# Route-table PSUM staging moved from the transpose bank to the rank bank, with its schedule and waits, and a new bank order for the last expert slots

A Trainium2 kernel in raw Bass, reviewed for correctness before it was run.

## The reference

~~~python
import numpy as np
import jax
import jax.numpy as jnp
def _softmax(x, axis=-1):
    return jax.nn.softmax(x, axis=axis)
def _gelu(x):
    return jax.nn.gelu(x, approximate=True)
def _silu(x):
    return jax.nn.silu(x)
def _sigmoid(x):
    return jax.nn.sigmoid(x)
def _layernorm(x, axis=-1, eps=1e-05):
    m = jnp.mean(x, axis=axis, keepdims=True)
    v = jnp.var(x, axis=axis, keepdims=True)
    return (x - m) / jnp.sqrt(v + eps)
def _scatter_add(tgt, idx, src, axis=0):
    return tgt.at[idx].add(src)
def _segment_sum(src, seg, n):
    return jax.ops.segment_sum(src, seg, n)
kernel_name = 'mk_adj_ffn_d1_adj_r2_c386f8'
def setup_inputs(seed: int=0):
    np.random.seed(seed)
    _w = jnp.asarray
    def _rec_inputs():
        import jax
        import jax.numpy as jnp
        _gk = jax.random.key(seed)
        x = -0.0002928 + 1 * jax.random.normal(jax.random.fold_in(_gk, 1), (64, 128, 128), jnp.float32)
        _a = jax.random.bernoulli(jax.random.fold_in(_gk, 2), 0.015625, (64, 128, 128))
        _a = jnp.logical_or(_a, jnp.swapaxes(_a, -1, -2))
        _a = jnp.logical_or(_a, jnp.eye(128, dtype=bool))
        adj = _a.astype(jnp.int32)
        return (x, adj)
    x, adj = _rec_inputs()
    def _L0_gnn_setup():
        import jax, jax.numpy as jnp
        import numpy as np
        OUT = 128
        NUM_LAYERS = 3
        def _gru_cell(inp, h, w_ih, w_hh, b_ih, b_hh):
            gi = inp @ w_ih.T + b_ih
            gh = h @ w_hh.T + b_hh
            i_r, i_z, i_n = jnp.split(gi, 3, axis=-1)
            h_r, h_z, h_n = jnp.split(gh, 3, axis=-1)
            r = jax.nn.sigmoid(i_r + h_r)
            z = jax.nn.sigmoid(i_z + h_z)
            n = jnp.tanh(i_n + r * h_n)
            return (1.0 - z) * n + z * h
        key = jax.random.key(seed)
        ks = jax.random.split(key, 8)
        B, N, D = (32, 256, 128)
        x = jax.random.normal(ks[0], (B, N, D), dtype=jnp.float32)
        adj = jax.random.randint(ks[1], (B, N, N), 0, 2, dtype=jnp.int32)
        s = 1.0 / np.sqrt(OUT)
        weight = jax.random.uniform(ks[2], (NUM_LAYERS, OUT, OUT), jnp.float32, -s, s)
        w_ih = jax.random.uniform(ks[3], (3 * OUT, OUT), jnp.float32, -s, s)
        w_hh = jax.random.uniform(ks[4], (3 * OUT, OUT), jnp.float32, -s, s)
        b_ih = jax.random.uniform(ks[5], (3 * OUT,), jnp.float32, -s, s)
        b_hh = jax.random.uniform(ks[6], (3 * OUT,), jnp.float32, -s, s)
        return {'x': x, 'adj': adj, 'weight': weight, 'w_ih': w_ih, 'w_hh': w_hh, 'b_ih': b_ih, 'b_hh': b_hh}
    _L0_gnn_all = _L0_gnn_setup()
    _L0_gnn_in = {k: v for k, v in _L0_gnn_all.items() if k in ('weight', 'w_ih', 'w_hh', 'b_ih', 'b_hh')}
    del _L0_gnn_all
    def _L0_ffn_setup():
        import jax, jax.numpy as jnp
        import numpy as np
        C = 128
        HID = 512
        E = 8
        TEMP = 1.0
        key = jax.random.key(seed)
        ks = jax.random.split(key, 7)
        x = jax.random.normal(ks[0], (8, 8192, C), dtype=jnp.float32)
        W1 = jax.random.normal(ks[1], (C, HID), dtype=jnp.float32) * 0.02
        b1 = jnp.zeros((HID,), dtype=jnp.float32)
        Wg = jax.random.normal(ks[2], (HID, E), dtype=jnp.float32) * 0.02
        bg = jnp.zeros((E,), dtype=jnp.float32)
        Wd = jax.random.normal(ks[3], (E, HID, C), dtype=jnp.float32) * 0.02
        bd = jnp.zeros((E, C), dtype=jnp.float32)
        return {'x': x, 'W1': W1, 'b1': b1, 'Wg': Wg, 'bg': bg, 'Wd': Wd, 'bd': bd}
    _L0_ffn_all = _L0_ffn_setup()
    _L0_ffn_in = {k: v for k, v in _L0_ffn_all.items() if k in ('W1', 'b1', 'Wg', 'bg', 'Wd', 'bd')}
    del _L0_ffn_all
    return {'x': x, 'adj': adj, 'L0_gnn_weight': _L0_gnn_in['weight'], 'L0_gnn_w_ih': _L0_gnn_in['w_ih'], 'L0_gnn_w_hh': _L0_gnn_in['w_hh'], 'L0_gnn_b_ih': _L0_gnn_in['b_ih'], 'L0_gnn_b_hh': _L0_gnn_in['b_hh'], 'L0_ffn_W1': _L0_ffn_in['W1'], 'L0_ffn_b1': _L0_ffn_in['b1'], 'L0_ffn_Wg': _L0_ffn_in['Wg'], 'L0_ffn_bg': _L0_ffn_in['bg'], 'L0_ffn_Wd': _L0_ffn_in['Wd'], 'L0_ffn_bd': _L0_ffn_in['bd']}
def reference(x, adj, L0_gnn_weight, L0_gnn_w_ih, L0_gnn_w_hh, L0_gnn_b_ih, L0_gnn_b_hh, L0_ffn_W1, L0_ffn_b1, L0_ffn_Wg, L0_ffn_bg, L0_ffn_Wd, L0_ffn_bd):
    import jax
    import jax.numpy as jnp
    def _L0_gnn_ref(x, adj, weight, w_ih, w_hh, b_ih, b_hh):
        import jax, jax.numpy as jnp
        import numpy as np
        OUT = 128
        NUM_LAYERS = 3
        def _gru_cell(inp, h, w_ih, w_hh, b_ih, b_hh):
            gi = inp @ w_ih.T + b_ih
            gh = h @ w_hh.T + b_hh
            i_r, i_z, i_n = jnp.split(gi, 3, axis=-1)
            h_r, h_z, h_n = jnp.split(gh, 3, axis=-1)
            r = jax.nn.sigmoid(i_r + h_r)
            z = jax.nn.sigmoid(i_z + h_z)
            n = jnp.tanh(i_n + r * h_n)
            return (1.0 - z) * n + z * h
        A = (adj != 0).astype(x.dtype)
        h = x
        L = weight.shape[0]
        for i in range(L):
            m = jnp.einsum('bnd,de->bne', h, weight[i])
            aggr = jnp.einsum('bst,bsd->btd', A, m)
            h = _gru_cell(aggr, h, w_ih, w_hh, b_ih, b_hh)
        return h
    def _L0_ffn_ref(x, W1, b1, Wg, bg, Wd, bd):
        import jax, jax.numpy as jnp
        import numpy as np
        C = 128
        HID = 512
        E = 8
        TEMP = 1.0
        orig_shape = x.shape
        xf = x.reshape(-1, orig_shape[-1])
        H = jax.nn.gelu(xf @ W1 + b1, approximate=False)
        probs = jax.nn.softmax((H @ Wg + bg) / TEMP, axis=-1)
        assign = jnp.argmax(probs, axis=-1)
        out = jnp.zeros_like(xf)
        for e in range(Wd.shape[0]):
            y = H @ Wd[e] + bd[e]
            sel = (assign == e)[:, None]
            out = out + jnp.where(sel, probs[:, e:e + 1] * y, 0.0)
        return out.reshape(orig_shape)
    x = x + _L0_gnn_ref(_layernorm(x, axis=-1), adj, L0_gnn_weight, L0_gnn_w_ih, L0_gnn_w_hh, L0_gnn_b_ih, L0_gnn_b_hh)
    x = x + _L0_ffn_ref(_layernorm(x, axis=-1), L0_ffn_W1, L0_ffn_b1, L0_ffn_Wg, L0_ffn_bg, L0_ffn_Wd, L0_ffn_bd)
    return x
_drawn_inputs = setup_inputs
def setup_inputs(seed=0):
    import zlib
    import numpy as np
    out = dict(_drawn_inputs(seed))
    spreads = {'L0_ffn_b1': (0.0, 0.8), 'L0_ffn_bg': (0.0, 0.5), 'L0_ffn_bd': (0.0, 0.681)}
    factors = {'L0_ffn_W1': 5.896, 'L0_ffn_Wg': 5.659, 'L0_ffn_Wd': 7.728}
    for name, (base, spread) in spreads.items():
        noise = np.random.default_rng([zlib.crc32(name.encode()), seed]).standard_normal(out[name].shape)
        drawn = base * np.exp(spread * noise) if base else spread * noise
        out[name] = jnp.asarray(drawn.astype(out[name].dtype))
    for name, factor in factors.items():
        out[name] = (out[name] * factor).astype(out[name].dtype)
    return out
~~~

## The kernel before

This version passed the check below.

Parts that the change does not touch are left out, as marked.

~~~python
import concourse.bass as bass
from concourse import mybir
from contextlib import ExitStack
fp32 = mybir.dt.float32
f32r = mybir.dt.float32r
bf16 = mybir.dt.bfloat16
i32 = mybir.dt.int32
u32 = mybir.dt.uint32
ALU = mybir.AluOpType
ACT = mybir.ActivationFunctionType
AX = mybir.AxisListType
P = 128
GR = 4
NT = GR * P
LAYERS = 3
QUAD = 4
UNITS = QUAD * LAYERS
def build(nc, x, adj, W, w_ih, w_hh, b_ih, b_hh, W1, b1, Wg, bg, Wd, bd, out):
    GRAPHS = x.shape[0]
    GROUPS = GRAPHS // GR
    QUADS = GROUPS // QUAD
    TOK = GRAPHS * P
    HID = W1.shape[1]
    KC = HID // P
    CT = P // KC
    E = Wd.shape[0]
    EPS = 1e-5
    REGION = TOK + P
    ROW = P + 4
    MEAN, RSTD, PROB, TOKEN = P, P + 1, P + 2, P + 3
    SLOTS = (TOK + E * (P - 1)) // P
    SGROUPS = -(-SLOTS // GR)
    FINE = SGROUPS - 3
    RING = 6
    NOBODY = 1 << 20
    EARLY = 8
    ACT_ROWS = 3
    EARLY_SG = (EARLY * GR - E + 1) // GR
    EARLY_SLOTS = EARLY_SG * GR
    LATE_SLOTS = SLOTS - EARLY_SLOTS
    h_out = out.rearrange("a n c -> (a n) c")
    sorted_rows = nc.dram_tensor("sorted_rows", ((E + 1) * REGION, ROW), fp32).ap()
    ctx = ExitStack()
    with ctx:
        def sb(name, shape, dt=fp32):
            return ctx.enter_context(nc.sbuf_tensor(name, shape, dt))
        def sem(name):
            return ctx.enter_context(nc.semaphore(name))
        ident = sb("ident", [P, P])
        half = sb("half", [P, QUAD * GR])
        before = sb("before", [P, P], bf16)
# ... lines 52 to 69 left out
        A = sb("A", [P, QUAD, NT], f32r)
# ... lines 71 to 105 left out
        first_used = sb("first_used", [P, 1])
        tab = sb("tab", [P, 3])
        tables = sb("tables", [1, 3, P], i32)
        row_tab, wd_tab, bd_tab = (tables[:, k, :] for k in range(3))
        pad_tab = sb("pad_tab", [1, E], i32)
        padrow = sb("padrow", [P, ROW])
        adj_f = adj_i[:, :, :].rearrange("p g n -> p (g n)").bitcast(fp32)
        HT = adj_f[:, 0:2 * KC * NT].rearrange("p (b k n) -> p b k n", b=2, k=KC)
        rows = adj_f[:, 2 * KC * NT:2 * KC * NT + RING * GR * ROW].rearrange(
            "p (b s r) -> p b s r", b=RING, s=GR)
        home = sb("home", [P, SGROUPS, GR], u32)
        yb = r_sb[:, :, :].rearrange("p b (s c) -> p b s c", s=GR)
        yo = cand[:, :, :].rearrange("p b (s c) -> p b s c", s=GR)
        bank = [ctx.enter_context(nc.psum_tensor(f"bank{i}", [P, NT], fp32)) for i in range(8)]
        pR, pZ, pGH, pGI, pAG, pT, pF, pX = bank
        WF = (pGI, pF, pX)
        LG = (pX, pAG)
        hh_in, ih_in, wl_in = sem("hh_in"), sem("ih_in"), sem("wl_in")
        ffn_in = sem("ffn_in")
        padded = sem("padded")
        b_in = sem("b_in")
        x_in, adj_in = [sem("x_in"), sem("x_in_odd")], [sem("adj_in"), sem("adj_in_odd")]
        passed = sem("passed")
        blank_ok = sem("blank_ok")
        c_id, c_msk, c_gp, c_dv = sem("c_id"), sem("c_msk"), sem("c_gp"), sem("c_dv")
        hh_tr, ih_tr, wl_tr, wt_sb, wf_ps = (sem(n) for n in ("hh_tr", "ih_tr", "wl_tr", "wt_sb", "wf_ps"))
        whi_done, wlo_done = sem("whi_done"), sem("wlo_done")
        w1_hi_done, w1_lo_done = sem("w1_hi_done"), sem("w1_lo_done")
        hh_ps, r_ps, z_ps, in_ps, ag_ps, t_ps, f_ps = (
            sem(n) for n in ("hh_ps", "r_ps", "z_ps", "in_ps", "ag_ps", "t_ps", "f_ps"))
        aghi_ok, r_ok, z_ok, n_ok, hnhi_ok, hthi_ok, h0_ok, h0hi_ok, x0hi_ok = (
            sem(n) for n in ("aghi_ok", "r_ok", "z_ok", "n_ok", "hnhi_ok", "hthi_ok", "h0_ok", "h0hi_ok", "x0hi_ok"))
        aglo_ok, h_ok, hnlo_ok, h0lo_ok, rhn_ok, cand_ok, x1_ok, adj_ok = (
# ... lines 139 to 141 left out
        diff_ok, zd_ok, htlo_ok, x0lo_ok, x0lo_first = (
            sem(n) for n in ("diff_ok", "zd_ok", "htlo_ok", "x0lo_ok", "x0lo_first"))
        g_bn, g_mv, g_rstd, g_xn, g_t, g_xhi, g_xlo, g_w1, g_h, g_lg, g_lgT = (
            sem("g_" + n) for n in ("bn", "mv", "rstd", "xn", "t", "xhi", "xlo", "w1", "h", "lg", "lgT"))
        g_dve, g_sh, g_oh, g_th, g_rk, g_prob, g_pos, g_out, g_pdve, g_place, g_base = (
# ... lines 147 to 149 left out
        g_early, g_late = g_out, sem("g_out_late")
        tb, t_ch, tab_ps, tab_ok, pad_ok = sem("tb"), sem("t_ch"), sem("tab_ps"), sem("tab_ok"), sem("pad_ok")
        t_made, t_ends, t_zero, t_used, t_late = (sem("t_" + n) for n in ("made", "ends", "zero", "used", "late"))
        e_in, e_xn, e_t, e_xhi, e_xlo, e_w1, e_h, e_y, e_yb, e_yo, e_out = (
            sem("e_" + n) for n in ("in", "xn", "t", "xhi", "xlo", "w1", "h", "y", "yb", "yo", "out"))
        e_home = sem("e_home")
# ... lines 156 to 167 left out
        UN = UNITS * QUADS
        KINDS = {"all": (0, 1, 2), "first": (0,), "later": (1, 2), "inner": (0, 1), "last": (2,)}
# ... lines 170 to 181 left out
        def ahead(s):
            return (3, 3, 2, 1, 3) if s < 3 else (9, 8, 5, 2, 2)
        STATS, SCALE, NORMAL, SPLIT, EDGES = range(5)
        EARLY_STATS = GROUPS - QUAD
        GATE_STATS = 3 + UNITS
        def before_gate(g):
            return GATE_STATS + (g // QUAD) * UNITS + (g % QUAD) * 2
        FIRST_STEPS = 3
        RETIRE = (6, 12)
        DVE_LOW = (0, 2)
        ACT_UNITS = 2
        FFN_WEIGHTS = UN - 9
        GATE_ROWS = UN - 7
# ... lines 195 to 198 left out
        FFN_LOADS = 16 * 6
# ... lines 200 to 207 left out
        def _(sp):
# ... lines 209 to 235 left out
            def load_rows(sg):
# ... lines 237 to 239 left out
                for j in range(slots(sg)):
                    sp.dma_start(rows[:, sg % RING, j, :], in_four(sorted_rows[bass.ds(start[j], P), :])).then_inc(
                        e_in[sg % RING], 16)
            sp.wait_ge(tab_ok, 1)
            sp.wait_ge(g_early, EARLY * GR * 16)
            for sg in range(RING):
                load_rows(sg)
# ... lines 247 to 250 left out
            for sg in range(RING, EARLY_SG):
                load_rows(sg)
            sp.wait_ge(tab_ok, 2)
            sp.wait_ge(g_late, (GROUPS - EARLY) * GR * 16)
            sp.wait_ge(pad_ok, (E + 1) * 16)
            for sg in range(EARLY_SG, SGROUPS):
# ... lines 257 to 260 left out
        def _(pool):
            nc.gpsimd.memset(ident[:], 0.0).then_inc(c_id, 1)
            nc.gpsimd.memset(ones[:], 1.0).then_inc(c_msk, 1)
            nc.gpsimd.memset(wg_sb[:], 0.0).then_inc(padded, 1)
# ... lines 265 to 333 left out
            def row_scales(batch):
# ... lines 335 to 343 left out
                nc.gpsimd.tensor_tensor(gshift[:, which], gshift[:, which], var, ALU.mult).then_inc(g_shift, 1)
            def gate_step(s):
                g = s - 3
                if s == 3:
                    row_scales(QUADS - 1)
                if inside(g, GROUPS):
# ... lines 350 to 354 left out
                    for j in range(GR):
                        nc.gpsimd.indirect_dma_start(
                            out=sorted_rows, out_offset=bass.IndirectOffsetOnAxis(ap=pos[:, g, j:j + 1], axis=0),
                            in_=xrow[:, g * GR + j, :], in_offset=None).then_inc(g_early if g < EARLY else g_late, 16)
            def step(s):
                if inside(s - 1, SGROUPS):
# ... lines 361 to 386 left out
        def _(pe):
# ... lines 388 to 391 left out
            def weight_turned(k, o, done):
                for j in range(3):
                    last = nc.tensor.transpose(o[:, j * P:(j + 1) * P], wraw[:, 3 * k + j, :], ident[:])
                last.then_inc(done, 1)
            def fused(l):
                nc.tensor.matmul(WF[l][:, 0:3 * P], wT[:, 3 + l, :], wT[:, 0:3, :].rearrange("p g e -> p (g e)"),
                                 start=True, stop=True).then_inc(wf_ps, 1)
            def unit_turned(u):
                if layer(u) == 0:
                    hold(pe, xn_ok, made("first", u))
                    src = xn
                else:
                    hold(pe, h_ok, made("all", u - 4))
                    src = hT
                hold(pe, h0_ok, made("first", u - 1))
                for j in range(GR):
                    last = nc.tensor.transpose(pT[:, j * P:(j + 1) * P], src[:, u % QUAD, j * P:(j + 1) * P], ident[:])
                last.then_inc(t_ps, 1)
            def neighbours(u):
                if layer(u) == 0:
                    hold(pe, adj_ok, made("first", u))
                    hold(pe, x0hi_ok, made("first", u))
                    if u in DVE_LOW:
                        pe.wait_ge(x0lo_first, DVE_LOW.index(u) + 1)
                    else:
                        pe.wait_ge(x0lo_ok, made("first", u) - sum(v < u for v in DVE_LOW))
                else:
                    hold(pe, hnhi_ok, made("later", u))
                    hold(pe, hnlo_ok, made("later", u))
                for j in range(GR):
                    c = slice(j * P, (j + 1) * P)
                    nc.tensor.matmul(pAG[:, c], hn_hi[:, u % 2, c], A[:, u % QUAD, c], start=True, stop=False)
                    last = nc.tensor.matmul(pAG[:, c], hn_lo[:, u % 2, c], A[:, u % QUAD, c], start=False, stop=True)
                last.then_inc(ag_ps, 1)
            def rehearse(count):
                for _ in range(count):
                    nc.tensor.matmul(pAG[:], blank[:, 0:P], blank[:], start=True, stop=True)
            def opening():
                pe.wait_ge(blank_ok, 1)
# ... lines 431 to 445 left out
            def step_gnn(s):
                g, b = s % QUAD, s % 2
                if exists(s):
                    if layer(s) == 0:
                        hold(pe, h0hi_ok, made("first", s))
                        hold(pe, h0lo_ok, made("first", s))
                    else:
                        hold(pe, hthi_ok, made("inner", s - 4))
                        hold(pe, htlo_ok, made("inner", s - 4))
# ... lines 455 to 461 left out
                if exists(u) and layer(u) == LAYERS - 1:
                    hold(pe, h_ok, made("all", u))
                    hold(pe, x1_ok, made("last", u - 1))
                    for j in range(GR):
                        last = nc.tensor.transpose(pF[:, j * P:(j + 1) * P], hT[:, u % QUAD, j * P:(j + 1) * P], ident[:])
                    last.then_inc(f_ps, 1)
                u = s + 1
# ... lines 469 to 483 left out
                            hold(pe, cand_ok, made("all", s - 1))
                        w = slice(k * P, (k + 1) * P)
                        three(o[:], wf_hi[:, layer(s), w], wf_lo[:, layer(s), w], ag_hi[:, b, :], ag_lo[:, b, :],
                              start=(k == 2), stop=True).then_inc(done, 1)
                if s < FIRST_STEPS:
                    unit_turned(u)
                if s == 0:
                    fused(1)
                    fused(2)
                if exists(u):
                    neighbours(u)
            def turned(g):
                pe.wait_ge(g_xn_act, g + 1)
                if g >= ACT_ROWS:
                    pe.wait_ge(g_xn, g - ACT_ROWS + 1)
                if g == EARLY + 5:
                    pe.wait_ge(tab_ok, 1)
                hold(pe, g_xlo, g)
                for j in range(GR):
                    last = nc.tensor.transpose(pT[:, j * P:(j + 1) * P], xn[:, g % 4, j * P:(j + 1) * P], ident[:])
                last.then_inc(g_t, 1)
            HB = (pR, pZ, pGH, pGI)
            def hidden(xb, chunks, done, n=NT):
                for k in chunks:
                    w = slice(k * P, (k + 1) * P)
                    three(HB[k][:, 0:n], w1_hi[:, w], w1_lo[:, w], hT_hi[:, xb, 0:n], hT_lo[:, xb, 0:n],
                          start=True, stop=True).then_inc(done, 1)
            def gate_step(s):
                if inside(s + 1, GROUPS):
                    turned(s + 1)
                if s + 1 == GROUPS:
                    hold(pe, g_xlo, GROUPS)
                    turned_rows(0)
                if s == GROUPS:
                    rows_ready(0)
                    pe.wait_ge(g_h, GROUPS * KC - 2)
                    hidden(0, (0, 1), e_w1)
                    turned_rows(1)
                if inside(s, GROUPS):
                    if s == 0:
                        pe.wait_ge(w1_hi_done, 1)
                        pe.wait_ge(w1_lo_done, 1)
                        for read in (r_ok, z_ok, rhn_ok, cand_ok):
                            pe.wait_ge(read, UN)
                    pe.wait_ge(g_xhi, s + 1)
                    pe.wait_ge(g_xlo, s + 1)
                    hold(pe, g_h, s * KC - 2)
                    hidden(s % 2, (0, 1), g_w1)
                if inside(s - 1, GROUPS):
# ... lines 533 to 536 left out
                    for k in range(KC):
                        quarter = HT[:, (s - 1) % 2, k, :].rearrange("p (g q t) -> p q g t", g=GR, q=P // CT)
                        for q in range(P // CT):
                            last = nc.tensor.matmul(LG[(s - 1) % 2][q * CT:(q + 1) * CT, 0:P], wg_sb[:, k, :], quarter[:, q, :, :],
                                                    start=(k == 0), stop=(k == KC - 1), tile_position=(0, q * CT))
                    last.then_inc(g_lg, 1)
# ... lines 543 to 548 left out
                if inside(s - 2, GROUPS):
                    b = (s - 2) % 2
                    if s == 2:
                        pe.wait_ge(c_msk, 3)
                        pe.wait_ge(x1_ok, GROUPS)
                    pe.wait_ge(g_oh, s - 1)
                    hold(pe, g_pos, s - 2)
                    nc.tensor.matmul(pF[:, 0:(GR + 1) * E], before[:], oh[:, b, :, :].rearrange("p g e -> p (g e)"),
                                     start=True, stop=False)
                    for j in range(1, GR + 1):
                        last = nc.tensor.matmul(pF[:, j * E:(GR + 1) * E], ones[:],
                                                oh[:, b, 0:GR + 1 - j, :].rearrange("p g e -> p (g e)"),
                                                start=False, stop=(j == GR))
                    last.then_inc(g_rk, 1)
            def table(n):
                pe.wait_ge(t_made, n * 3)
                if n == 1:
                    pe.wait_ge(g_xlo, EARLY + 5)
                else:
                    pe.wait_ge(e_xlo, 4)
                for k in range(3):
                    last = nc.tensor.matmul(pT[0:1, k * P:(k + 1) * P], tab[:, k:k + 1], ident[:],
                                            start=True, stop=True)
                last.then_inc(tab_ps, 1)
            def rows_ready(sg):
                pe.wait_ge(e_xhi, sg + 1)
                pe.wait_ge(e_xlo, sg + 1)
                hold(pe, e_h, sg * KC)
            def turned_rows(sg):
                pe.wait_ge(e_xn, sg * GR + slots(sg))
                if sg == 4:
                    pe.wait_ge(tab_ok, 2)
                for j in range(slots(sg)):
                    last = nc.tensor.transpose(pT[:, j * P:(j + 1) * P], xn[:, sg % 2, j * P:(j + 1) * P], ident[:])
                last.then_inc(e_t, 1)
            held = []
            def weights_at(sg):
                if sg == 0:
                    pe.wait_ge(tab_ok, 1)
                if sg == EARLY_SG:
                    pe.wait_ge(tab_ok, 2)
                return places(mybir.EngineType.PE, wd_tab, sg, (E - 1) * KC * P)
            def expert(sg, j, o, at):
                for k in range(KC):
                    last = nc.tensor.matmul(o, HT[:, sg % 2, k, j * P:(j + 1) * P], wd_sb[:, bass.ds(at + k * P, P)],
                                            start=(k == 0), stop=(k == KC - 1))
                return last
            def slot_alone(sg, j, at):
                n = sg * GR + j
                hold(pe, e_yb, n - 2 if n >= FINE * GR + 3 else FINE * GR)
                expert(sg, j, YB[(n - FINE * GR) % 3][:, 0:P], at[j]).then_inc(e_y, 1)
            YB = (pF, pX, pAG)
            def step(s):
                if inside(s, SGROUPS):
                    rows_ready(s)
                    hidden(s % 2, (0, 1), e_w1)
                    at = weights_at(s - 1)
                    hidden(s % 2, (2, 3), e_w1)
                    if s == SGROUPS - 2:
                        held.append(weights_at(s))
                if inside(s + 1, SGROUPS):
                    turned_rows(s + 1)
                if inside(s - 1, SGROUPS):
                    o = (pX, pAG)[(s - 1) % 2]
                    if s - 1 < 2:
                        pe.wait_ge(g_lgT, GROUPS - 1 + (s - 1))
                    pe.wait_ge(e_h, s * KC)
                    if s - 1 < FINE:
                        hold(pe, e_yb, (s - 2) * GR)
                        for j in range(GR):
                            last = expert(s - 1, j, o[:, j * P:(j + 1) * P], at[j])
                        last.then_inc(e_y, GR)
                    else:
                        for j in range(GR):
                            slot_alone(s - 1, j, at)
# ... lines 624 to 629 left out
                at_two = weights_at(two)
                slot_alone(one, 1, at_one)
                hidden(two % 2, (1, 2), e_w1, cols(two))
                slot_alone(one, 2, at_one)
                hidden(two % 2, (3,), e_w1, cols(two))
                slot_alone(one, 3, at_one)
                pe.wait_ge(e_h, SGROUPS * KC)
                for j in range(slots(two)):
                    slot_alone(two, j, at_two)
            opening()
            for s in range(UN):
                step_gnn(s)
            for s in range(3):
                step_gnn(UN + s)
                gate_step(s)
            for s in range(3, EARLY + 4):
                gate_step(s)
            table(1)
            for s in range(EARLY + 4, GROUPS + 1):
                gate_step(s)
            step(1)
            gate_step(GROUPS + 1)
            step(2)
            table(2)
            for s in range(3, SGROUPS - 1):
                step(s)
            last_rows()
        @block.scalar
        def _(act):
            act.dma_start(wraw[:, 0:3, :], w_ih.rearrange("(g p) e -> p g e", p=P)).then_inc(ih_in, 16)
            act.dma_start(wraw[:, 6:9, :], W.rearrange("l d e -> d l e")).then_inc(wl_in, 16)
            act.dma_start(bi[:], b_ih.rearrange("(k p) -> p k", p=P), allow_slow_non_contiguous=True).then_inc(b_in, 16)
            act.dma_start(bh[:], b_hh.rearrange("(k p) -> p k", p=P), allow_slow_non_contiguous=True).then_inc(b_in, 16)
            def fused_high(l):
                act.wait_ge(wf_ps, l + 1)
                nc.scalar.activation(wf_hi[:, l, :], WF[l][:, 0:3 * P], ACT.Copy).then_inc(whi_done, 1)
            def opening():
# ... lines 667 to 675 left out
                act.wait_ge(t_ps, 1)
                nc.scalar.activation(hT_hi[:, 0, :], pT[:], ACT.Copy).then_inc(h0hi_ok, 1)
                fused_high(0)
                act.wait_ge(h0lo_ok, 1)
                nc.scalar.activation(hT[:, 0, :], pT[:], ACT.Copy).then_inc(h0_ok, 1)
            def new_state(u):
                hold(act, cand_ok, made("all", u))
# ... lines 683 to 700 left out
            def rows_turned_high(u):
                hold(act, t_ps, made("all", u))
                nc.scalar.activation(hT_hi[:, u % QUAD, :], pT[:], ACT.Copy).then_inc(h0hi_ok, 1)
            def reset(u):
                hold(act, r_ps, made("all", u))
# ... lines 706 to 709 left out
            def step_gnn(s):
                b, u = s % 2, s + 1
                if exists(s):
                    hold(act, ag_ps, made("all", s))
                    nc.scalar.activation(ag_hi[:, b, :], pAG[:], ACT.Copy).then_inc(aghi_ok, 1)
                if exists(s - 1):
                    new_state(s - 1)
# ... lines 717 to 733 left out
                if exists(u) and s >= FIRST_STEPS:
                    if layer(u) == 0:
                        rows_turned_high(u)
                    else:
                        hold(act, t_ps, made("all", u))
                        nc.scalar.activation(hn_hi[:, u % 2, :], pT[:], ACT.Copy).then_inc(hnhi_ok, 1)
                if u == UN:
                    turned_high(0)
# ... lines 742 to 744 left out
                if first(u):
                    act.wait_ge(h0lo_ok, made("first", u))
                    nc.scalar.activation(hT[:, u % QUAD, :], pT[:], ACT.Copy).then_inc(h0_ok, 1)
                if s == 0:
                    fused_high(1)
# ... lines 750 to 759 left out
            def turned_high(g):
                act.wait_ge(g_t, g + 1)
                nc.scalar.activation(hT_hi[:, g % 2, :], pT[:], ACT.Copy).then_inc(g_xhi, 1)
            def gelus(hb, s, chunks, ready, done, n=NT):
                for k in chunks:
                    hold(act, ready, s * KC + k + 1)
                    nc.scalar.activation(HT[:, hb, k, 0:n], HB[k][:, 0:n], ACT.Gelu, bias=b1c[:, k:k + 1]).then_inc(done, 1)
            HB = (pR, pZ, pGH, pGI)
            def gate_step(s):
                if s > 0 and inside(s + 1, GROUPS):
                    turned_high(s + 1)
# ... lines 771 to 792 left out
            def expert_high(sg):
                n = cols(sg)
                act.wait_ge(e_t, sg + 1)
                nc.scalar.activation(hT_hi[:, sg % 2, 0:n], pT[:, 0:n], ACT.Copy).then_inc(e_xhi, 1)
            def step(s):
                hold(act, e_y, (s - 1) * GR)
# ... lines 799 to 809 left out
        def _(dve):
# ... lines 811 to 845 left out
            def turned_low(g):
                dve.wait_ge(g_xhi, g + 1)
                tt(hT_lo[:, g % 2, :], pT[:], hT_hi[:, g % 2, :].bitcast(fp32), ALU.subtract).then_inc(g_xlo, 1)
            def adjacency(u):
                dve.wait_ge(adj_in[group(u) % 2], (group(u) // 2 + 1) * 16)
                ts(A[:, u % QUAD, :].rearrange("p (g n) -> p g n", g=GR),
                   adj_i[:, graph0(u):graph0(u) + GR, :], 0, None, ALU.not_equal).then_inc(adj_ok, 1)
            def first_rows_low(u):
                dve.wait_ge(h0hi_ok, made("first", u))
                tt(hT_lo[:, u % QUAD, :], pT[:], hT_hi[:, u % QUAD, :].bitcast(fp32), ALU.subtract).then_inc(h0lo_ok, 1)
            def fused_low(l):
                dve.wait_ge(whi_done, l + 2)
# ... lines 858 to 900 left out
            def neighbours_low(u):
                hold(dve, aghi_ok, made("all", u))
                tt(ag_lo[:, u % 2, :], pAG[:], ag_hi[:, u % 2, :].bitcast(fp32), ALU.subtract).then_inc(aglo_ok, 1)
            def reset(u):
                hold(dve, r_ok, made("all", u))
# ... lines 906 to 918 left out
            def step_gnn(s):
                look = ahead(s)
                measured, edges = s + look[STATS], s + look[EDGES]
                def residual(u):
                    hold(dve, f_ps, made("last", u))
                    gx = xres[:, graph0(u):graph0(u) + GR, :]
                    tt(gx, pF[:].rearrange("p (g n) -> p g n", g=GR), gx, ALU.add).then_inc(x1_ok, 1)
                def rows_low(u):
                    if layer(u) == 0:
                        hold(dve, h0hi_ok, made("first", u))
                        tt(hT_lo[:, u % QUAD, :], pT[:], hT_hi[:, u % QUAD, :].bitcast(fp32), ALU.subtract).then_inc(h0lo_ok, 1)
                    else:
                        hold(dve, hnhi_ok, made("later", u))
                        tt(hn_lo[:, u % 2, :], pT[:], hn_hi[:, u % 2, :].bitcast(fp32), ALU.subtract).then_inc(hnlo_ok, 1)
                if exists(s):
                    neighbours_low(s)
# ... lines 935 to 979 left out
            ROUTE, PLACE, SOFT = 3, 3, 4
            def gate_step(s):
# ... lines 982 to 1005 left out
                if place:
                    dve.wait_ge(g_rk, s - 2)
                    tt(rk[:, d, :, :], pF[:, 0:GR * E].rearrange("p (g e) -> p g e", g=GR),
                       base[:].unsqueeze(1).to_broadcast([P, GR, E]), ALU.add).then_inc(g_place, 1)
                if route and place:
# ... lines 1011 to 1021 left out
                if place:
                    dve.wait_ge(g_place, m + 1)
                    tt(base[:], pF[:, GR * E:(GR + 1) * E], base[:], ALU.add).then_inc(g_base, 1)
                    tt(rk[:, d, :, :], rk[:, d, :, :], oh[:, d, 0:GR, :], ALU.mult).then_inc(g_place, 1)
                if stat:
# ... lines 1027 to 1034 left out
                    gate_stats(measured, 2)
                if route:
                    dve.wait_ge(g_dve, n + 2)
                    red(mv8[:, b, :], mt[:, b, :, :], AX.X, ALU.max).then_inc(g_dve, 1)
                if place:
                    dve.wait_ge(g_place, m + 3)
                    nc.vector.tensor_copy(pos[:, s - 3, :], posf[:, d, :]).then_inc(g_pos, 1)
                if stat:
                    gate_stats(measured, 3).then_inc(g_bn, 1)
                if route:
                    dve.wait_ge(g_dve, n + 3)
                    tt(oh[:, b, 0:GR, :], mt[:, b, :, :], mv8[:, b, :].unsqueeze(2).to_broadcast([P, GR, E]),
                       ALU.is_equal).then_inc(g_oh, 1)
                if stat:
                    gate_moments(measured)
                if turn:
                    turned_low(s + 1)
                if s + 1 in (GROUPS, GROUPS + 1):
                    split_rows(s + 1 - GROUPS)
                if s == EARLY + 3:
                    full_blocks_placed()
                if route:
                    dve.wait_ge(g_th, s - 1)
                    ts(den[:, b, :, :], th[:, b, :, :], -1.0, 1.0, ALU.mult, ALU.add).then_inc(g_pdve, 1)
                if norm:
                    dve.wait_ge(g_rstd, (s + 3) // QUAD + 1)
                    gate_normal(s + 3, 2)
                if route:
                    dve.wait_ge(g_pdve, k + 1)
                    nc.vector.reciprocal(num[:, b, :, :], den[:, b, :, :]).then_inc(g_pdve, 1)
                if norm:
                    gate_normal(s + 3, 3).then_inc(g_xn, 1)
                if route:
                    dve.wait_ge(g_pdve, k + 2)
                    stt(ex[:, b, :, :], th[:, b, :, :], 1.0, num[:, b, :, :], ALU.add, ALU.mult).then_inc(g_pdve, 1)
                if route:
                    dve.wait_ge(g_pdve, k + 3)
                    red(ssum[:, b, :], ex[:, b, :, :], AX.X, ALU.add).then_inc(g_pdve, 1)
                if route:
                    dve.wait_ge(g_pdve, k + 4)
                    nc.vector.reciprocal(xrow[:, (s - 2) * GR:(s - 1) * GR, PROB], ssum[:, b, :]).then_inc(g_prob, 1)
                if place:
                    dve.wait_ge(g_base, s - 2)
            def tabled(first, count, nth):
                dve.wait_ge(tab_ps, nth)
                nc.vector.tensor_copy(tables[:, :, first:first + count],
                                      pT[0:1, 0:3 * P].rearrange("o (k p) -> o k p", k=3)[:, :, 0:count]).then_inc(tab_ok, 1)
            def full_blocks_counted():
                tt(nf[:], base[:], ecap[:], ALU.subtract).then_inc(t_ch, 1)
                dve.wait_ge(t_ch, 3)
                nc.vector.tensor_copy(ni[:], nf[:]).then_inc(t_ch, 1)
                dve.wait_ge(t_ch, 4)
                ts(ni[:], ni[:], 7, None, ALU.arith_shift_right).then_inc(t_ch, 1)
                dve.wait_ge(t_ch, 5)
                nc.vector.tensor_copy(nblk[:], ni[:]).then_inc(t_ch, 1)
                dve.wait_ge(t_ch, 6)
                tt(cumt[:], tri[:], nblk[:].unsqueeze(1).to_broadcast([P, E, E]), ALU.mult).then_inc(t_ch, 1)
                ts(skip[:], nblk[:], float(-P), float(REGION), ALU.mult, ALU.add).then_inc(t_ch, 1)
                dve.wait_ge(t_ch, 8)
                red(cum[:], cumt[:], AX.X, ALU.add).then_inc(t_ch, 1)
                dve.wait_ge(t_ch, 9)
                ts(le[:], cum[:], slot[:, 0:1], None, ALU.is_le).then_inc(t_ch, 1)
                tt(room[:], nblk[:], cum[:], ALU.subtract).then_inc(t_ch, 1)
            def full_blocks_placed():
# ... lines 1099 to 1102 left out
                red(rsum[:], cum[:], AX.X, ALU.add).then_inc(t_ch, 1)
                ts(tab[:, 1:2], esum[:], float(E - 1), float(KC * P), ALU.min, ALU.mult).then_inc(t_made, 1)
                ts(tab[:, 2:3], esum[:], float(E - 1), float(P), ALU.min, ALU.mult).then_inc(t_made, 1)
                dve.wait_ge(t_ch, 14)
                stt(rsum[:], slot[:], float(P), rsum[:], ALU.mult, ALU.add).then_inc(t_ch, 1)
                dve.wait_ge(t_ch, 15)
                ts(tab[:, 0:1], rsum[:], float(E * REGION), None, ALU.min).then_inc(t_made, 1)
                ts(room[:], room[:], float(EARLY_SLOTS), 0.0, ALU.add, ALU.max).then_inc(t_used, 1)
                dve.wait_ge(t_used, 1)
                dve.wait_ge(t_zero, 1)
# ... lines 1113 to 1118 left out
            def rest():
# ... lines 1120 to 1142 left out
                red(rsum[:], cum[:], AX.X, ALU.add).then_inc(t_late, 1)
                ts(tab[:, 1:2], esum[:], float(E - 1), float(KC * P), ALU.min, ALU.mult).then_inc(t_made, 1)
                ts(tab[:, 2:3], esum[:], float(E - 1), float(P), ALU.min, ALU.mult).then_inc(t_made, 1)
                dve.wait_ge(t_late, 13)
                stt(rsum[:], slot[:], float(P), rsum[:], ALU.mult, ALU.add).then_inc(t_late, 1)
                dve.wait_ge(t_late, 14)
                ts(tab[:, 0:1], rsum[:], first_used[:, 0:1], float(E * REGION), ALU.add, ALU.min).then_inc(t_made, 1)
            def split_rows(sg):
                n = cols(sg)
                dve.wait_ge(e_xhi, sg + 1)
                tt(hT_lo[:, sg % 2, 0:n], pT[:, 0:n], hT_hi[:, sg % 2, 0:n].bitcast(fp32), ALU.subtract).then_inc(e_xlo, 1)
            def rows_normal(sg):
                b, r = sg % 2, sg % RING
# ... lines 1156 to 1161 left out
            def step(s):
                fine = s - 1 >= FINE
                if inside(s + 1, SGROUPS) and not fine:
                    split_rows(s + 1)
                if inside(s + 2, SGROUPS):
                    rows_normal(s + 2)
                if inside(s - 1, SGROUPS):
                    b, r = (s - 1) % 2, (s - 1) % RING
                    o = (pX, pAG)[b]
                    if s >= 3:
                        dve.wait_ge(e_out[b], landed(s - 3, 2))
                    if s - 1 == 0:
                        dve.wait_ge(tab_ok, 1)
                    if s - 1 == EARLY_SG:
                        dve.wait_ge(tab_ok, 2)
                    at = places(mybir.EngineType.DVE, bd_tab, s - 1, (E - 1) * P)
                    nc.vector.tensor_copy(home[:, s - 1, 0:slots(s - 1)], rows[:, r, 0:slots(s - 1), TOKEN]).then_inc(e_home, 1)
# ... lines 1179 to 1183 left out
                    if fine:
                        for j in range(slots(s - 1)):
                            n = (s - 1) * GR + j
                            dve.wait_ge(e_y, n + 1)
                            product(j, YB[(n - FINE * GR) % 3][:, 0:P]).then_inc(e_yb, 1)
                            dve.wait_ge(e_yb, n + 1)
                            result(j).then_inc(e_yo, 1)
                            if j == 0 and inside(s + 1, SGROUPS):
                                split_rows(s + 1)
                    else:
                        dve.wait_ge(e_y, s * GR)
                        for j in range(GR):
                            last = product(j, o[:, j * P:(j + 1) * P])
                        last.then_inc(e_yb, GR)
                        dve.wait_ge(e_yb, s * GR)
                        for j in range(GR):
                            last = result(j)
                        last.then_inc(e_yo, GR)
            YB = (pF, pX, pAG)
            opening()
            for s in range(FIRST_STEPS):
                first_step(s)
            for s in range(FIRST_STEPS, UN):
                step_gnn(s)
            for s in range(3):
                step_gnn(UN + s)
                gate_step(s)
            for s in range(3, EARLY + 3):
                gate_step(s)
            full_blocks_counted()
            gate_step(EARLY + 3)
            tabled(0, EARLY_SLOTS, 1)
            for s in range(EARLY + 4, GROUPS - 1):
                gate_step(s)
            rows_normal(0)
            gate_step(GROUPS - 1)
            rows_normal(1)
            gate_step(GROUPS)
            rows_normal(2)
            gate_step(GROUPS + 1)
            step(1)
            gate_step(GROUPS + 2)
            rest()
            step(2)
            tabled(EARLY_SLOTS, LATE_SLOTS, 2)
            for s in range(3, SGROUPS + 1):
                step(s)
_INS = ['x', 'adj', 'L0_gnn_weight', 'L0_gnn_w_ih', 'L0_gnn_w_hh', 'L0_gnn_b_ih', 'L0_gnn_b_hh',
        'L0_ffn_W1', 'L0_ffn_b1', 'L0_ffn_Wg', 'L0_ffn_bg', 'L0_ffn_Wd', 'L0_ffn_bd']
def kernel(**inputs):
# ... lines 1234 to 1239 left out
    for name in _INS:
        a = _np.ascontiguousarray(inputs[name])
        arrays[f"in_{name}_dram"] = a
        args.append(nc.dram_tensor(f"in_{name}_dram", a.shape, _mybir.dt.from_np(a.dtype), kind="ExternalInput").ap())
    shape = inputs['x'].shape
    args.append(nc.dram_tensor("out_0_dram", shape, _mybir.dt.float32, kind="ExternalOutput").ap())
# ... lines 1246 to 1249 left out
~~~

## The change

The two small table transposes stop borrowing `pT`, so the row transposes of the gate and expert phases need no longer wait for the table copy. They land in unused columns of the rank bank, `TAB = pF[0:1, P:4 * P]`, and the first table moves inside gate step 12 on both PE and DVE. The last single-slot expert products rotate through `(pF, pAG, pX)`, so the first two can start before the previous group has been fully read.

~~~diff
--- before.py
+++ after.py
@@ -119,8 +119,9 @@
         bank = [ctx.enter_context(nc.psum_tensor(f"bank{i}", [P, NT], fp32)) for i in range(8)]
         pR, pZ, pGH, pGI, pAG, pT, pF, pX = bank
         WF = (pGI, pF, pX)
         LG = (pX, pAG)
+        TAB = pF[0:1, P:4 * P]
         hh_in, ih_in, wl_in = sem("hh_in"), sem("ih_in"), sem("wl_in")
         ffn_in = sem("ffn_in")
         padded = sem("padded")
         b_in = sem("b_in")
@@ -495,10 +496,8 @@
             def turned(g):
                 pe.wait_ge(g_xn_act, g + 1)
                 if g >= ACT_ROWS:
                     pe.wait_ge(g_xn, g - ACT_ROWS + 1)
-                if g == EARLY + 5:
-                    pe.wait_ge(tab_ok, 1)
                 hold(pe, g_xlo, g)
                 for j in range(GR):
                     last = nc.tensor.transpose(pT[:, j * P:(j + 1) * P], xn[:, g % 4, j * P:(j + 1) * P], ident[:])
                 last.then_inc(g_t, 1)
@@ -510,8 +509,10 @@
                           start=True, stop=True).then_inc(done, 1)
             def gate_step(s):
                 if inside(s + 1, GROUPS):
                     turned(s + 1)
+                if s == EARLY + 4:
+                    table(1)
                 if s + 1 == GROUPS:
                     hold(pe, g_xlo, GROUPS)
                     turned_rows(0)
                 if s == GROUPS:
@@ -561,24 +562,19 @@
                                                 start=False, stop=(j == GR))
                     last.then_inc(g_rk, 1)
             def table(n):
                 pe.wait_ge(t_made, n * 3)
-                if n == 1:
-                    pe.wait_ge(g_xlo, EARLY + 5)
-                else:
-                    pe.wait_ge(e_xlo, 4)
+                hold(pe, tab_ok, n - 1)
                 for k in range(3):
-                    last = nc.tensor.matmul(pT[0:1, k * P:(k + 1) * P], tab[:, k:k + 1], ident[:],
+                    last = nc.tensor.matmul(TAB[:, k * P:(k + 1) * P], tab[:, k:k + 1], ident[:],
                                             start=True, stop=True)
                 last.then_inc(tab_ps, 1)
             def rows_ready(sg):
                 pe.wait_ge(e_xhi, sg + 1)
                 pe.wait_ge(e_xlo, sg + 1)
                 hold(pe, e_h, sg * KC)
             def turned_rows(sg):
                 pe.wait_ge(e_xn, sg * GR + slots(sg))
-                if sg == 4:
-                    pe.wait_ge(tab_ok, 2)
                 for j in range(slots(sg)):
                     last = nc.tensor.transpose(pT[:, j * P:(j + 1) * P], xn[:, sg % 2, j * P:(j + 1) * P], ident[:])
                 last.then_inc(e_t, 1)
             held = []
@@ -594,11 +590,12 @@
                                             start=(k == 0), stop=(k == KC - 1))
                 return last
             def slot_alone(sg, j, at):
                 n = sg * GR + j
-                hold(pe, e_yb, n - 2 if n >= FINE * GR + 3 else FINE * GR)
+                k = n - FINE * GR
+                hold(pe, e_yb, n - 2 if k >= 3 else (0, (FINE - 1) * GR, FINE * GR)[k])
                 expert(sg, j, YB[(n - FINE * GR) % 3][:, 0:P], at[j]).then_inc(e_y, 1)
-            YB = (pF, pX, pAG)
+            YB = (pF, pAG, pX)
             def step(s):
                 if inside(s, SGROUPS):
                     rows_ready(s)
                     hidden(s % 2, (0, 1), e_w1)
@@ -641,12 +638,9 @@
                 step_gnn(s)
             for s in range(3):
                 step_gnn(UN + s)
                 gate_step(s)
-            for s in range(3, EARLY + 4):
-                gate_step(s)
-            table(1)
-            for s in range(EARLY + 4, GROUPS + 1):
+            for s in range(3, GROUPS + 1):
                 gate_step(s)
             step(1)
             gate_step(GROUPS + 1)
             step(2)
@@ -1046,8 +1040,10 @@
                     tt(oh[:, b, 0:GR, :], mt[:, b, :, :], mv8[:, b, :].unsqueeze(2).to_broadcast([P, GR, E]),
                        ALU.is_equal).then_inc(g_oh, 1)
                 if stat:
                     gate_moments(measured)
+                if s == EARLY + 4:
+                    tabled(0, EARLY_SLOTS, 1)
                 if turn:
                     turned_low(s + 1)
                 if s + 1 in (GROUPS, GROUPS + 1):
                     split_rows(s + 1 - GROUPS)
@@ -1077,9 +1073,9 @@
                     dve.wait_ge(g_base, s - 2)
             def tabled(first, count, nth):
                 dve.wait_ge(tab_ps, nth)
                 nc.vector.tensor_copy(tables[:, :, first:first + count],
-                                      pT[0:1, 0:3 * P].rearrange("o (k p) -> o k p", k=3)[:, :, 0:count]).then_inc(tab_ok, 1)
+                                      TAB.rearrange("o (k p) -> o k p", k=3)[:, :, 0:count]).then_inc(tab_ok, 1)
             def full_blocks_counted():
                 tt(nf[:], base[:], ecap[:], ALU.subtract).then_inc(t_ch, 1)
                 dve.wait_ge(t_ch, 3)
                 nc.vector.tensor_copy(ni[:], nf[:]).then_inc(t_ch, 1)
@@ -1198,9 +1194,9 @@
                         dve.wait_ge(e_yb, s * GR)
                         for j in range(GR):
                             last = result(j)
                         last.then_inc(e_yo, GR)
-            YB = (pF, pX, pAG)
+            YB = (pF, pAG, pX)
             opening()
             for s in range(FIRST_STEPS):
                 first_step(s)
             for s in range(FIRST_STEPS, UN):
@@ -1211,9 +1207,8 @@
             for s in range(3, EARLY + 3):
                 gate_step(s)
             full_blocks_counted()
             gate_step(EARLY + 3)
-            tabled(0, EARLY_SLOTS, 1)
             for s in range(EARLY + 4, GROUPS - 1):
                 gate_step(s)
             rows_normal(0)
             gate_step(GROUPS - 1)
~~~

## The check

The check is the build for the chip, then a run in the instruction-level simulator with its race detector on. The run must end, and the outputs must be finite and agree with the reference within bounds. The ways it can end:

A. it passes
B. a data race: two accesses to the same memory (SBUF, PSUM or DRAM) that nothing orders, a PSUM bank conflict among them
C. a semaphore race: a wait that different increments can meet, or an increment or clear that is not ordered with a wait and can change what the wait sees
D. deadlock or hang: instructions wait on each other for ever, whether the build finds the cycle, the simulator stops, or the run times out
E. NaN or inf turns up in an output or on the way
F. wrong values: finite, but they differ from the reference by more than the check allows
G. a read of memory that was never written or still holds another tile's data, or an access out of bounds
H. the build refuses the kernel: no space, an operand or instruction that the hardware rules do not allow, or a check of the builder such as low-precision accumulation
I. the chip stops the program with an error

## The review, before the run

Sizes: GROUPS = 16, E = 8, SLOTS = 71, SGROUPS = 18, FINE = 15, EARLY = 8, EARLY_SG = 6, EARLY_SLOTS = 24. The changed gate step is s = EARLY + 4 = 12.

**pF around table(1): least trusted.** In the gate phase PE writes rank counts to `pF[:, 0:(GR + 1) * E]`, columns 0 to 39 on all partitions. DVE reads them one step later. The table now uses partition 0, columns 128 to 511, of the same 2 KiB bank. The bytes are disjoint, but the bank and quadrant 0 are shared. The Trainium skill's PSUM page says two engines must be ordered per bank and quadrant, and that disjoint columns still collide.

*Table write against rank reads.*
- PE step 11 ranks group 9.
- PE step 12 runs `turned(13)` and then `table(1)`, which waits only for `t_made >= 3`. `hold(pe, tab_ok, n - 1)` is a hold at 0.
- The third `t_made` comes from `full_blocks_placed()` in DVE step 11.
- DVE reads group 9's ranks in step 12: `dve.wait_ge(g_rk, s - 2)` with s = 12, then the `rk` add and the `base` add, both from `pF`.
- `turned(13)` waits on `g_xlo` 13 (DVE step 11), `g_xn` 11 (DVE step 10) and `g_xn_act` 14. The last must precede ACT's own `turned_high(13)` at the start of its step 12.
- None of these follows DVE's step-12 reads. DVE's wait on `tab_ps` comes after those reads and orders nothing backwards.

*Table read against the next rank write.*
- After `table(1)`, PE step 12 reaches the rank matmuls of group 10. They wait for `g_oh >= 11` and `g_pos >= 10`.
- DVE step 12 issues both increments before `tabled(0, EARLY_SLOTS, 1)`, which is placed after the `g_oh` instruction.
- The shown PE code has no `tab_ok >= 1` wait before that rank write. The old one at `turned(13)` is deleted, and `weights_at(0)` comes much later.
- PE may therefore write `pF` while DVE copies `TAB` from it. Both sides are released by nearly the same DVE instruction, so a real overlap is likely.

The old code fenced `pT` on both sides, with `g_xlo >= 13` before the table and `tab_ok >= 1` after it. The new code has no equivalent for `pF`.

**Values if the overlap is ignored.** Each table matmul is a complete start/stop group. PE program order keeps it outside the five-matmul rank group. `start=True` clears written bits, not data, so ranks and table both survive. Wrong values are unlikely.

**table(2).** It waits for `t_made >= 6`, produced in `rest()` after DVE `gate_step(18)`, the last step with a place read. `tab_ok >= 1` covers the old `TAB` read. The next `pF` write is slot 60, after `weights_at(6)` has waited for `tab_ok` 2. Safe.

**pT after the removals.** `turned(g)` still holds `g_xlo` at g. `rows_ready(s)` waits `e_xhi` and `e_xlo` before `turned_rows(s + 1)`. Safe.

**Fine slots.**
- Slot 60 uses `pF`, free since table 2.
- Slot 61 uses `pAG`, last read for group 13, with `e_yb >= 56`.
- Slot 62 uses `pX`, last read for group 14, with `e_yb >= 60`.
- Later slots wait for `n - 2`, the reader of slot n - 3.
- Both `YB` tuples match on PE and DVE. Safe.

**Deadlock.** PE `table(1)` needs DVE step 11, and DVE `tabled` needs PE `table(1)`. PE's step-11 rank needs `g_oh` 10, issued earlier in DVE step 11. No cycle.

**Semaphore counts.** `tab_ps` reaches 1 then 2, `tab_ok` 1 then 2, `t_made` 3 then 6, each from one engine in order. Safe.

**Reuse of `tab`.** `rest()` rewrites it after DVE has waited `tab_ps >= 1`. Safe.

**Shapes.** `TAB` is [1, 384], sliced in three blocks of 128 and viewed as k = 3, the same geometry as before. The output starts at partition 0. All copied columns are written.

The remaining doubt is whether the detector works per bank or per byte. The kernel gives 128-column results their own banks (`LG`, `YB`), which fits a per-bank rule.

A 0.16, B 0.77, C 0.01, D 0.02, E 0.00, F 0.02, G 0.01, H 0.01, I 0.00

Forecast: B

## The result

The version failed with a data race.

~~~text
PsumBankConflict: PSUM bank conflict (core 0): DVE READ(bank6) and the earlier PE WRITE(bank6) both use PSUM bank 6, partitions 0-31, and nothing orders them: the earlier instruction is PE instruction #1960 and engine DVE is only synchronized with PE instructions through #1953. Two engines may not access one 2048-byte PSUM bank within the same 32-partition quadrant at the same time, reads included and whether or not their bytes overlap (here partitions 0-0 on PE and 0-127 on DVE): the bank is one single-ported RAM per partition and the hardware does not arbitrate. On trn2 the NEFF runs to completion and NRT reports TRAINIUM_NC_ERROR_TYPE_PSUM_COLLISION (NRT_EXEC_COMPLETED_WITH_ERR, code 1004), a colliding read can return corrupted data and a colliding Activation or DVE write is mostly dropped; measured for every pairing of a PE write, an Activation read or write and a DVE read or write in one block, clean across quadrants and across banks. Order the two with a semaphore wait, or put them on different banks. (neuron-cc's scheduler fences such pairs, in a pass concourse does not run; Tile serializes the accesses to each PSUM bank.)
Prior Instruction I-4477 :  PE Matmult out=[dt.float32@bank6_set+384:[[512, 1], [1, 128]]] in=[dt.float32@ident_set:[[128, 128], [1, 128]], dt.float32@tab_set+2:[[3, 128], [1, 1]]] start_tensor_calc=True stop_tensor_calc=True tile_size=(128, 32) tile_position=(0, 0)  update:S[tab_ps]++1
Current Instruction I-9671 : DVE TensorTensor wait:S[g_rk]>=10 out=[dt.float32@rk_set+32:[[64, 128], [1, 32]]] in=[dt.float32@bank6_set:[[512, 128], [1, 32]], dt.float32@base_set:[[8, 128], [0, 4], [1, 8]]] op=AluOpType.add  update:S[g_place]++1
~~~

## The repair

A later version passed the same check. Against the failing version:

~~~diff
--- before.py
+++ after.py
@@ -114,18 +114,19 @@
         rows = adj_f[:, 2 * KC * NT:2 * KC * NT + RING * GR * ROW].rearrange(
             "p (b s r) -> p b s r", b=RING, s=GR)
         home = sb("home", [P, SGROUPS, GR], u32)
         yb = r_sb[:, :, :].rearrange("p b (s c) -> p b s c", s=GR)
         yo = cand[:, :, :].rearrange("p b (s c) -> p b s c", s=GR)
         bank = [ctx.enter_context(nc.psum_tensor(f"bank{i}", [P, NT], fp32)) for i in range(8)]
         pR, pZ, pGH, pGI, pAG, pT, pF, pX = bank
         WF = (pGI, pF, pX)
         LG = (pX, pAG)
+        RANKED = EARLY + 2
         TAB = pF[0:1, P:4 * P]
         hh_in, ih_in, wl_in = sem("hh_in"), sem("ih_in"), sem("wl_in")
         ffn_in = sem("ffn_in")
         padded = sem("padded")
         b_in = sem("b_in")
         x_in, adj_in = [sem("x_in"), sem("x_in_odd")], [sem("adj_in"), sem("adj_in_odd")]
         passed = sem("passed")
         blank_ok = sem("blank_ok")
         c_id, c_msk, c_gp, c_dv = sem("c_id"), sem("c_msk"), sem("c_gp"), sem("c_dv")
@@ -548,28 +549,32 @@
                     pe.wait_ge(g_h, GROUPS * KC)
                     hidden(0, (2, 3), e_w1)
                 if inside(s - 2, GROUPS):
                     b = (s - 2) % 2
                     if s == 2:
                         pe.wait_ge(c_msk, 3)
                         pe.wait_ge(x1_ok, GROUPS)
                     pe.wait_ge(g_oh, s - 1)
                     hold(pe, g_pos, s - 2)
+                    if s == EARLY + 4:
+                        pe.wait_ge(tab_ok, 1)
                     nc.tensor.matmul(pF[:, 0:(GR + 1) * E], before[:], oh[:, b, :, :].rearrange("p g e -> p (g e)"),
                                      start=True, stop=False)
                     for j in range(1, GR + 1):
                         last = nc.tensor.matmul(pF[:, j * E:(GR + 1) * E], ones[:],
                                                 oh[:, b, 0:GR + 1 - j, :].rearrange("p g e -> p (g e)"),
                                                 start=False, stop=(j == GR))
                     last.then_inc(g_rk, 1)
             def table(n):
                 pe.wait_ge(t_made, n * 3)
                 hold(pe, tab_ok, n - 1)
+                if n == 1:
+                    pe.wait_ge(g_pos, RANKED)
                 for k in range(3):
                     last = nc.tensor.matmul(TAB[:, k * P:(k + 1) * P], tab[:, k:k + 1], ident[:],
                                             start=True, stop=True)
                 last.then_inc(tab_ps, 1)
             def rows_ready(sg):
                 pe.wait_ge(e_xhi, sg + 1)
                 pe.wait_ge(e_xlo, sg + 1)
                 hold(pe, e_h, sg * KC)
             def turned_rows(sg):
~~~

## Which parts matter

Each of these was run through the same check:

- only the part of the repair at lines 123 to 123 (from `TAB = pF[0:1, P:4 * P]`) of the failing version: failed with a data race, as before
- only the part of the repair at lines 557 to 557 (from `nc.tensor.matmul(pF[:, 0:(GR + 1) * E], before[:], oh[:, b, :, :].rear`) of the failing version: failed with a data race, as before
- the repair without its part at lines 557 to 557 (from `nc.tensor.matmul(pF[:, 0:(GR + 1) * E], before[:], oh[:, b, :, :].rear`) of the failing version: failed with a data race ("PsumBankConflict: PSUM bank conflict (core 0): PE WRITE(bank6) and the earlier DVE READ(bank6) both use PSUM bank 6, partitions 0-31, and nothing orders them: the earlier instruction is DVE instruction #787 and engine PE is only synchronized with DVE instructions through #786. Two engines may not access one 2048-byte PSUM bank within the same 32-partition quadrant at the same time, reads included and whether or not their bytes overlap (here partitions 0-0 on DVE and 0-127 on PE): the bank is one single-ported RAM per partition and the hardware does not a")
- the repair without its part at lines 567 to 567 (from `for k in range(3):`) of the failing version: failed with a data race, as before

## Why

**The fault.** The change moves the table's PSUM staging from `pT` to `TAB = pF[0:1, P:4 * P]`. `pF` is bank 6, which also holds the rank counts in `pF[:, 0:(GR + 1) * E]`. The columns do not meet: ranks use 0 to 39 and the table uses 128 to 511. The 2 KiB bank and partitions 0-31 are shared, and the check requires accesses from two engines to be ordered per bank and quadrant.

**Order of events at s = 12 (EARLY + 4).**
- In step 11 PE writes the ranks of group 9 into `pF`, the tenth increment of `g_rk`.
- In step 12 PE runs `turned(13)` and then `table(1)`, which needs only `t_made` at 3. `hold(pe, tab_ok, n - 1)` asks for 0.
- `t_made` reaches 3 in DVE step 11, through `full_blocks_placed()`. So PE may write `TAB` before DVE begins step 12.
- In step 12 DVE waits `g_rk` at s - 2 = 10 and then reads `pF[:, 0:GR * E]` for the `rk` add.

The message names this pair. The PE Matmult writes `bank6_set+384` from `tab_set+2`; that is k = 2, since P + 2 * P = 384. The DVE TensorTensor carries `wait:S[g_rk]>=10`.

DVE is synchronized with PE only through #1953, and the write is #1960. The seven from #1954 through #1960 fit four transposes and three table matmuls after the last rank matmul, if standalone waits carry no number. DVE's own wait on `tab_ps` stands later in step 12, so it orders nothing before it.

**A second gap.** DVE copies `TAB` in `tabled(0, EARLY_SLOTS, 1)`, after the instruction that increments `g_oh`. PE's rank write of group 10 needs `g_oh` at 11 and `g_pos` at 10. Both come before the copy, so that write and the copy were unordered. The change had removed the `tab_ok` wait in `turned(g)`.

**The repair.** Each side of the table's stay in `pF` gets its own wait.
- `pe.wait_ge(g_pos, RANKED)`, with RANKED = 10, holds `table(1)` until DVE's step 12 has passed its `pF` reads for group 9. In DVE order the `rk` and `base` adds precede the `pos` copy that increments `g_pos`. It is the count that the rank write at s = 12 already used.
- `pe.wait_ge(tab_ok, 1)` before the rank matmuls at s = 12 holds them until the table has been copied out.

The runs of parts decide that both are needed. Without the `g_pos` wait the failure is as before, and the `tab_ok` wait alone also fails as before. Without the `tab_ok` wait the first conflict is no longer the one reported. A different one is: a PE write on partitions 0-127 against an earlier DVE read on partition 0 alone. That shape fits the rank write and the `TAB` copy. The line `RANKED = EARLY + 2` only names the count; alone it changes nothing.

These are real semaphore orderings between the PE and DVE accesses, so they cure the fault rather than silence the check.

**Not involved.** The new `YB` order, the waits in `slot_alone`, the removed wait in `turned_rows` and `table(2)` are the same in the failing version and in the repaired version that passed.

**Not settled.** The runs do not show what the new waits cost in time. They also do not show whether a value would have gone wrong, because the detector's error is all that was reported. Returning the table to `pT` with its old waits is what the earlier passing version did.

## On a chip

It could do harm on a chip: by the Trainium skill's PSUM page, a TensorE write and a VectorE access to one bank and quadrant at the same time raise `PSUM_COLLISION` (status 1004) even on disjoint columns, and colliding reads mostly return wrong data. Whether the two overlap in time there depends on timing. No chip run of this kernel is shown.

## The review in hindsight

The forecast was right, and the deciding step was treating disjoint columns as no protection: "The bytes are disjoint, but the bank and quadrant 0 are shared." The review then listed the waits in `turned(13)` and `table(1)` and found that none follows DVE's step-12 reads. It added that the wait on `tab_ps` "comes after those reads and orders nothing backwards". That is the pair in the tool's message: the table write against the `rk` add waiting on `g_rk` at 10.

It also found the other side, group 10's rank write against the copy of `TAB`. The run without the `tab_ok` part reported a conflict of that shape. Its clearances of `pT`, the fine slots and `table(2)` agree with the repaired version, which left them alone and passed.

One weak point is the closing doubt whether the detector works per bank or per byte. It leaned on how the kernel lays out `LG` and `YB`, although the bank-and-quadrant rule it had already cited was stronger ground.

## What to carry to other kernels

When a PSUM result moves into unused columns of a bank that two engines already use for other data, treat the whole bank and quadrant as shared. For each stay of the new data, check at least two orderings: the earlier tenant's last read before the new write, and the new data's read before the earlier tenant's next write. A wait on the consumer that comes after its older reads protects neither. In this kernel, dropping either of the two waits left a bank conflict.
